# A change to a kernel

A Trainium2 kernel in Tile. Each change is traced through the code before it is run; then its result is given, and at the end why.

## The inputs

From the reference program:

~~~python
kernel_name = 'mk_gnn_preln_d1_gnn_r8_e49cb8'
_drawn_inputs = setup_inputs
def setup_inputs(seed: int=0):
    np.random.seed(seed)
    _w = jnp.asarray
    def _rec_inputs():
        import jax
        import jax.numpy as jnp
        _gk = jax.random.key(seed)
        x = -0.0003713 + 1 * jax.random.normal(jax.random.fold_in(_gk, 1), (6250, 256), jnp.float32)
        src = jax.random.randint(jax.random.fold_in(_gk, 2), (100000,), 0, 6250, jnp.int32)
        dst = jax.random.randint(jax.random.fold_in(_gk, 3), (100000,), 0, 6250, jnp.int32)
        _o = jnp.argsort(dst, stable=True)
        src = src[_o]
        dst = dst[_o]
        return (x, src, dst)
    x, src, dst = _rec_inputs()
    def _L0_gnn_setup():
        import jax, jax.numpy as jnp
        import numpy as np
        N = 6250
        E = 100000
        C = 256
        NOUT = 64
        NL = 4
        def _glorot(key, shape):
            fan_in, fan_out = (shape[-2], shape[-1])
            lim = np.sqrt(6.0 / (fan_in + fan_out)).astype(np.float32)
            return jax.random.uniform(key, shape, jnp.float32, -lim, lim)
        key = jax.random.key(seed)
        ks = jax.random.split(key, 16)
        inp = {'x': jax.random.normal(ks[0], (N, C), jnp.float32), 'src': jax.random.randint(ks[1], (E,), 0, N, jnp.int32), 'dst': jax.random.randint(ks[2], (E,), 0, N, jnp.int32), 'W1s': _glorot(ks[3], (NL - 1, C, C)), 'b1s': jax.random.normal(ks[4], (NL - 1, C), jnp.float32) * 0.01, 'W2s': _glorot(ks[5], (NL - 1, C, C)), 'b2s': jax.random.normal(ks[6], (NL - 1, C), jnp.float32) * 0.01, 'W3s': _glorot(ks[7], (NL - 1, C, C)), 'b3s': jax.random.normal(ks[8], (NL - 1, C), jnp.float32) * 0.01, 'cW1': _glorot(ks[9], (C, C)), 'cb1': jax.random.normal(ks[10], (C,), jnp.float32) * 0.01, 'cW2': _glorot(ks[11], (C, NOUT)), 'cb2': jax.random.normal(ks[12], (NOUT,), jnp.float32) * 0.01, 'cW3': _glorot(ks[13], (NOUT, C)), 'cb3': jax.random.normal(ks[14], (C,), jnp.float32) * 0.01}
        return inp
    _L0_gnn_all = _L0_gnn_setup()
    _L0_gnn_in = {k: v for k, v in _L0_gnn_all.items() if k in ('W1s', 'b1s', 'W2s', 'b2s', 'W3s', 'b3s', 'cW1', 'cb1', 'cW2', 'cb2', 'cW3', 'cb3')}
    del _L0_gnn_all
    return {'x': x, 'src': src, 'dst': dst, 'L0_gnn_W1s': _L0_gnn_in['W1s'], 'L0_gnn_b1s': _L0_gnn_in['b1s'], 'L0_gnn_W2s': _L0_gnn_in['W2s'], 'L0_gnn_b2s': _L0_gnn_in['b2s'], 'L0_gnn_W3s': _L0_gnn_in['W3s'], 'L0_gnn_b3s': _L0_gnn_in['b3s'], 'L0_gnn_cW1': _L0_gnn_in['cW1'], 'L0_gnn_cb1': _L0_gnn_in['cb1'], 'L0_gnn_cW2': _L0_gnn_in['cW2'], 'L0_gnn_cb2': _L0_gnn_in['cb2'], 'L0_gnn_cW3': _L0_gnn_in['cW3'], 'L0_gnn_cb3': _L0_gnn_in['cb3']}
def setup_inputs(seed=0):
    import zlib
    import numpy as np
    out = dict(_drawn_inputs(seed))
    spreads = {}
    factors = {'x': 36.531,
     'L0_gnn_b1s': 64.0,
     'L0_gnn_b2s': 39.015,
     'L0_gnn_b3s': 29.823,
     'L0_gnn_cb1': 200.0,
     'L0_gnn_cb2': 200.0,
     'L0_gnn_cb3': 200.0}
    for name, (base, spread) in spreads.items():
        noise = np.random.default_rng([zlib.crc32(name.encode()), seed]).standard_normal(out[name].shape)
        drawn = base * np.exp(spread * noise) if base else spread * noise
        out[name] = jnp.asarray(drawn.astype(out[name].dtype))
    for name, factor in factors.items():
        out[name] = (out[name] * factor).astype(out[name].dtype)
    return out
~~~

## The kernel

This version passes the check below.

~~~python
from contextlib import ExitStack
import concourse.bass as bass
import concourse.tile as tile
from concourse import mybir
from concourse.masks import make_identity
from concourse._compat import with_exitstack
F32 = mybir.dt.float32
I32 = mybir.dt.int32
U8 = mybir.dt.uint8
AF = mybir.ActivationFunctionType
OP = mybir.AluOpType
PSUM = bass.MemoryType.PSUM
DRAM = bass.MemoryType.DRAM
P = 128
@with_exitstack
def kernel_body(
    ctx: ExitStack,
    tc: tile.TileContext,
    x: bass.AP,
    src: bass.AP,
    dst: bass.AP,
    W1s: bass.AP,
    b1s: bass.AP,
    W2s: bass.AP,
    b2s: bass.AP,
    W3s: bass.AP,
    b3s: bass.AP,
    cW1: bass.AP,
    cb1: bass.AP,
    cW2: bass.AP,
    cb2: bass.AP,
    cW3: bass.AP,
    cb3: bass.AP,
    out: bass.AP,
):
    nc = tc.nc
    N, C = x.shape
    (E,) = src.shape
    NLAYER = W1s.shape[0]
    NOUT = cW2.shape[1]
    EPS = 1e-5
    KC = C // P
    NT = -(-N // P)
    LAST = N - (NT - 1) * P
    EC = -(-E // P)
    NB = NT + 1
    NTILE = (E + NT * (P - 1)) // P
    GR = 16
    NSLOT = -(-(NTILE + 1) // GR) * GR
    AHEAD = 8
    GN = 4
    groups = [(t, min(GN, NT - t)) for t in range(0, NT, GN)]
    const = ctx.enter_context(tc.tile_pool(name="const", bufs=1))
    dram = ctx.enter_context(tc.tile_pool(name="dram", bufs=1, space=DRAM))
    ident = const.tile([P, P], F32, name="ident")
    make_identity(nc, ident)
    iota_lo = const.tile([P, P], F32, name="iota_lo")
    nc.gpsimd.iota(iota_lo, pattern=[[1, P]], base=0, channel_multiplier=0,
                   allow_small_or_imprecise_dtypes=True)
    eps = const.tile([P, 1], F32, name="eps")
    nc.vector.memset(eps, EPS)
    zrow = const.tile([1, C], F32, name="zrow")
    nc.vector.memset(zrow, 0.0)
    acc = const.tile([P, NT * C], F32, name="acc")
    idx = const.tile([P, NSLOT], I32, name="idx")
    lo = const.tile([P, NSLOT], F32, name="lo")
    off = const.tile([1, NSLOT], I32, name="off")
    slots = dram.tile([P * NSLOT, 1], I32, name="slots")
    tables = [dram.tile([N + 1, C], F32, name=f"table{l}") for l in range(NLAYER + 1)]
    for tb in tables:
        nc.scalar.dma_start(out=tb[N:N + 1, :], in_=zrow)
    def rows_io(ap, t0, n, sb, load):
        whole = n if t0 + n < NT or LAST == P else n - 1
        if whole:
            d = ap[t0 * P:(t0 + whole) * P, :].rearrange("(t p) c -> p t c", p=P)
            s = sb[:, :whole, :]
            nc.sync.dma_start(out=s if load else d, in_=d if load else s)
        if whole < n:
            d = ap[(t0 + whole) * P:N, :]
            s = sb[:LAST, whole, :]
            nc.sync.dma_start(out=s if load else d, in_=d if load else s)
    def load_x(pool, t0, n):
        xt = pool.tile([P, GN, C], F32, name="xt", bufs=3)
        if t0 + n == NT and LAST < P:
            nc.vector.memset(xt[:, n - 1, :], 0.0)
        rows_io(x, t0, n, xt, True)
        return xt
    acc3 = acc.rearrange("p (t c) -> p t c", c=C)
    def norm_relu(pool):
        for t0, n in groups:
            xt = load_x(pool, t0, n)
            for i in range(n):
                stats = pool.tile([P, nc.vector.BN_STATS_DIM], F32, name="stats")
                nc.vector.bn_stats(stats, xt[:, i, :])
                mv = pool.tile([P, nc.vector.BN_AGGR_DIM], F32, name="mv")
                nc.vector.bn_aggr(mv, stats)
                std = pool.tile([P, 1], F32, name="std")
                nc.scalar.activation(std, mv[:, 1:2], AF.Sqrt, bias=eps)
                rstd = pool.tile([P, 1], F32, name="rstd")
                nc.vector.reciprocal(rstd, std)
                h = pool.tile([P, C], F32, name="h")
                nc.vector.tensor_scalar(h, xt[:, i, :], mv[:, 0:1], rstd[:, 0:1],
                                        op0=OP.subtract, op1=OP.mult)
                nc.scalar.activation(acc3[:, t0 + i, :], h, AF.Relu)
            rows_io(tables[0], t0, n, acc3[:, t0:t0 + n, :], False)
    with tc.tile_pool(name="prep", bufs=1) as prep, tc.tile_pool(
        name="norm", bufs=2
    ) as norm, tc.tile_pool(
        name="prep_ps", bufs=2, space=PSUM
    ) as pps, tc.tile_pool(name="prep_ps1", bufs=1, space=PSUM) as pps1:
        fill = prep.tile([P, NSLOT], I32, name="fill")
        nc.vector.memset(fill, N * P)
        nc.sync.dma_start(
            out=slots.rearrange("(p t) one -> p (t one)", p=P), in_=fill
        )
        full, rest = divmod(E, EC)
        dst_i = prep.tile([P, EC], I32, name="dst_i")
        nc.vector.memset(dst_i, NT * P)
        src_i = prep.tile([P, EC], I32, name="src_i")
        nc.vector.memset(src_i, N)
        for a, e in ((dst_i, dst), (src_i, src)):
            nc.sync.dma_start(
                out=a[:full, :], in_=e[0:full * EC].rearrange("(p c) -> p c", c=EC)
            )
            if rest:
                nc.sync.dma_start(
                    out=a[full:full + 1, :rest],
                    in_=e[full * EC:E].rearrange("(p c) -> p c", p=1),
                )
        hi_i = prep.tile([P, EC], I32, name="hi_i")
        nc.vector.tensor_scalar(hi_i, dst_i, 7, None, op0=OP.arith_shift_right)
        hi = prep.tile([P, EC], F32, name="hi")
        nc.vector.tensor_copy(hi, hi_i)
        lo_i = prep.tile([P, EC], I32, name="lo_i")
        nc.vector.tensor_scalar(lo_i, dst_i, P - 1, None, op0=OP.bitwise_and)
        packed = prep.tile([P, EC], I32, name="packed")
        nc.vector.tensor_scalar(packed, src_i, 7, None, op0=OP.logical_shift_left)
        nc.vector.tensor_tensor(packed, packed, lo_i, OP.bitwise_or)
        ones = prep.tile([P, P], F32, name="ones")
        nc.vector.memset(ones, 1.0)
        ones_row = prep.tile([P, EC], F32, name="ones_row")
        nc.vector.memset(ones_row, 1.0)
        before_i = prep.tile([P, P], I32, name="before_i")
        nc.gpsimd.iota(before_i, pattern=[[1, P]], base=0, channel_multiplier=-1)
        before = prep.tile([P, P], F32, name="before")
        nc.vector.tensor_scalar(before, before_i, 0.0, None, op0=OP.is_gt)
        iota_t = prep.tile([P, NSLOT], F32, name="iota_t")
        nc.gpsimd.iota(iota_t, pattern=[[1, NSLOT]], base=0, channel_multiplier=0,
                       allow_small_or_imprecise_dtypes=True)
        eq = prep.tile([P, NB, EC], U8, name="eq")
        cnt = prep.tile([P, NB], F32, name="cnt")
        for b in range(NB):
            nc.vector.tensor_scalar(eq[:, b, :], hi, float(b), None, op0=OP.is_equal,
                                    op1=OP.add, accum_out=cnt[:, b:b + 1])
        tot = pps1.tile([P, NB], F32, name="tot")
        nc.tensor.matmul(tot, ones, cnt, start=True, stop=True)
        tiles_i = prep.tile([P, NB], I32, name="tiles_i")
        nc.vector.tensor_scalar(tiles_i, tot, float(P - 1), None, op0=OP.add)
        nc.vector.tensor_scalar(tiles_i, tiles_i, 7, None, op0=OP.arith_shift_right)
        tiles = prep.tile([P, NB], F32, name="tiles")
        nc.vector.tensor_copy(tiles, tiles_i)
        ends = prep.tile([P, NB], F32, name="ends")
        nc.vector.tensor_tensor_scan(ends, ones_row[:, :NB], tiles, 0.0, op0=OP.mult, op1=OP.add)
        base = prep.tile([P, NB], F32, name="base")
        nc.vector.tensor_sub(base, ends, tiles)
        nc.vector.tensor_scalar(base, base, float(P), -1.0, op0=OP.mult, op1=OP.add)
        prior = pps1.tile([P, NB], F32, name="prior")
        nc.tensor.matmul(prior, before, cnt, start=True, stop=True)
        nc.vector.tensor_add(base, base, prior)
        tot_t = pps1.tile([P, 1], F32, name="tot_t")
        nc.tensor.matmul(tot_t[:NB], cnt, ones[:, :1], start=True, stop=True)
        tt_i = prep.tile([P, 1], I32, name="tt_i")
        nc.vector.tensor_scalar(tt_i[:NB], tot_t[:NB], float(P - 1), None, op0=OP.add)
        nc.vector.tensor_scalar(tt_i[:NB], tt_i[:NB], 7, None, op0=OP.arith_shift_right)
        tt = prep.tile([P, 1], F32, name="tt")
        nc.vector.tensor_copy(tt[:NB], tt_i[:NB])
        start_t = pps1.tile([P, 1], F32, name="tot_t")
        nc.tensor.matmul(start_t[:NB], before[:NB, :NB], tt[:NB], start=True, stop=True)
        first = prep.tile([P, 1], F32, name="first")
        nc.vector.tensor_copy(first[:NB], start_t[:NB])
        begun = prep.tile([P, NSLOT], F32, name="begun")
        nc.vector.tensor_scalar(begun[:NT], iota_t[:NT], first[:NT, 0:1], None, op0=OP.is_ge)
        for s in range(0, NSLOT, 512):
            w = min(512, NSLOT - s)
            row = pps1.tile([1, 512], F32, name="row")
            nc.tensor.matmul(row[:, :w], ones[:NT, :1], begun[:NT, s:s + w], start=True, stop=True)
            nc.vector.tensor_scalar(off[:, s:s + w], row[:, :w], -1.0, float(C),
                                    op0=OP.add, op1=OP.mult)
        rank = prep.tile([P, EC], F32, name="rank")
        nc.vector.memset(rank, 0.0)
        for b in range(NB):
            run = pps.tile([P, EC], F32, name="run")
            nc.vector.tensor_tensor_scan(run, ones_row, eq[:, b, :], base[:, b:b + 1],
                                         op0=OP.mult, op1=OP.add)
            nc.vector.copy_predicated(rank, eq[:, b, :], run)
        slot = prep.tile([P, EC], I32, name="slot")
        nc.vector.tensor_copy(slot, rank)
        lane = prep.tile([P, EC], I32, name="lane")
        nc.vector.tensor_scalar(lane, slot, P - 1, None, op0=OP.bitwise_and)
        nc.vector.tensor_scalar(slot, slot, 7, None, op0=OP.arith_shift_right)
        addr = prep.tile([P, EC], I32, name="addr")
        nc.vector.scalar_tensor_tensor(addr, lane, float(NSLOT), slot, op0=OP.mult, op1=OP.add)
        scatters = []
        for c in range(EC):
            st = nc.gpsimd.indirect_dma_start(
                out=slots[:, :],
                out_offset=bass.IndirectOffsetOnAxis(ap=addr[:, c:c + 1], axis=0),
                in_=packed[:, c:c + 1],
                in_offset=None,
            )
            tc.declare_no_dep(st.ins, group="scatter", reason="each edge has a slot of its own")
            tc.add_to_no_dep_group("scatter", st.ins)
            scatters.append(st.ins)
        norm_relu(norm)
        held = prep.tile([P, NSLOT], I32, name="held")
        ld = nc.sync.dma_start(out=held, in_=slots.rearrange("(p t) one -> p (t one)", p=P))
        for st in scatters:
            tc.add_manual_dep(
                ld.ins, st.name,
                mybir.DependencyInfo(mybir.DependencyClass.Sync, mybir.DependencyReason.DATA),
                reason="the scatters don't wait for each other",
            )
        nc.vector.tensor_scalar(idx, held, 7, None, op0=OP.arith_shift_right)
        held_lo = prep.tile([P, NSLOT], I32, name="held_lo")
        nc.vector.tensor_scalar(held_lo, held, P - 1, None, op0=OP.bitwise_and)
        nc.vector.tensor_copy(lo, held_lo)
    wpool = ctx.enter_context(tc.tile_pool(name="weights", bufs=1))
    def load_w(name, ap):
        k = ap.shape[0] // P
        w = wpool.tile([P, k, ap.shape[1]], F32, name=name)
        nc.scalar.dma_start(out=w, in_=ap.rearrange("(k p) n -> p k n", p=P))
        return w
    def load_b(name, ap):
        n = ap.shape[0]
        p = min(n, P)
        t = wpool.tile([p, n // p], F32, name=name)
        with nc.allow_non_contiguous_dma(reason="a bias, by partition"):
            nc.scalar.dma_start(out=t, in_=ap.rearrange("(k p) -> p k", p=p))
        return t
    def load_bcast(name, ap):
        t = wpool.tile([P, C], F32, name=name)
        nc.scalar.dma_start(out=t, in_=bass.AP(tensor=ap.tensor, offset=ap.offset,
                                               ap=[[0, P], [1, C]]))
        return t
    layers = []
    for l in range(NLAYER):
        layers.append((
            load_w(f"w1_{l}", W1s[l]), load_b(f"b1_{l}", b1s[l]),
            load_w(f"w2_{l}", W2s[l]), load_b(f"b2_{l}", b2s[l]),
            load_w(f"w3_{l}", W3s[l]), load_bcast(f"b3_{l}", b3s[l]),
        ))
    cw3 = wpool.tile([NOUT, C], F32, name="cw3")
    nc.scalar.dma_start(out=cw3, in_=cW3)
    head = (load_w("cw1", cW1), load_b("cb1", cb1), load_w("cw2", cW2), load_b("cb2", cb2),
            cw3, load_bcast("cb3", cb3))
    work = ctx.enter_context(tc.tile_pool(name="work", bufs=2))
    gath = ctx.enter_context(tc.tile_pool(name="gath", bufs=24))
    hots = ctx.enter_context(tc.tile_pool(name="hots", bufs=AHEAD + 4))
    ps_e = ctx.enter_context(tc.tile_pool(name="ps_e", bufs=3, space=PSUM))
    ps_m = ctx.enter_context(tc.tile_pool(name="ps_m", bufs=5, space=PSUM))
    def aggregate(table):
        rows, hot, at = {}, {}, {}
        def ready(j):
            rows[j] = gath.tile([P, C], F32, name="rows")
            nc.gpsimd.indirect_dma_start(
                out=rows[j], out_offset=None, in_=table[:, :],
                in_offset=bass.IndirectOffsetOnAxis(ap=idx[:, j:j + 1], axis=0),
            )
            hot[j] = hots.tile([P, P], F32, name="hot")
            nc.vector.tensor_scalar(hot[j], iota_lo, lo[:, j:j + 1], None, op0=OP.is_equal)
        with tc.manual_schedule(engines={mybir.EngineType.DVE}):
            for j in range(AHEAD):
                ready(j)
            for j in range(NTILE):
                if j % GR == 0:
                    _, at = nc.values_load_multi_w_load_instructions(
                        off[0:1, j:j + GR], engines=[mybir.EngineType.DVE],
                        min_val=0, max_val=(NT - 1) * C,
                    )
                if j + AHEAD < NTILE:
                    ready(j + AHEAD)
                sums = ps_e.tile([P, C], F32, name="sums")
                nc.tensor.matmul(sums, hot.pop(j), rows.pop(j), start=True, stop=True)
                dest = acc[:, bass.ds(at[j % GR], C)]
                nc.vector.tensor_tensor(dest, dest, sums, OP.add)
    def dense(hin, k, w, b, m, width, name):
        mc = -(-m // P)
        mp = min(m, P)
        ht = work.tile([P, KC, GN * P], F32, name=name)
        for i in range(mc):
            ps = ps_m.tile([P, GN * P], F32, name="ps")
            for c in range(k):
                nc.tensor.matmul(ps[:mp, :width], w[:, c, i * P:i * P + mp], hin[:, c, :width],
                                 start=(c == 0), stop=(c == k - 1))
            nc.scalar.activation(ht[:mp, i, :width], ps[:mp, :width], AF.Relu, bias=b[:mp, i:i + 1])
        return ht
    def mlp(weights, mid, table):
        w1, b1, w2, b2, w3, b3 = weights
        for t0, n in groups:
            width = n * P
            ht = work.tile([P, KC, GN * P], F32, name="ht")
            for c in range(KC):
                ps = ps_m.tile([P, GN * P], F32, name="ps")
                for i in range(n):
                    nc.tensor.transpose(ps[:, i * P:(i + 1) * P],
                                        acc3[:, t0 + i, c * P:(c + 1) * P], ident)
                nc.vector.tensor_copy(ht[:, c, :width], ps[:, :width])
            h1 = dense(ht, KC, w1, b1, C, width, "h1")
            h2 = dense(h1, KC, w2, b2, mid, width, "h2")
            if table is None:
                xt = load_x(work, t0, n)
                nc.gpsimd.tensor_tensor(xt[:, :n, :], xt[:, :n, :],
                                        b3[:, None, :].to_broadcast([P, n, C]), OP.add)
                o = work.tile([P, GN, C], F32, name="o")
            for i in range(0, n, 2):
                m = min(2, n - i)
                ps = ps_m.tile([P, 2, C], F32, name="ps")
                for q in range(m):
                    cols = slice((i + q) * P, (i + q + 1) * P)
                    if table is None:
                        nc.tensor.matmul(ps[:, q, :], h2[:mid, 0, cols], w3, start=True, stop=True)
                    else:
                        for c in range(KC):
                            nc.tensor.matmul(ps[:, q, :], h2[:, c, cols], w3[:, c, :],
                                             start=(c == 0), stop=(c == KC - 1))
                if table is None:
                    nc.vector.tensor_tensor(o[:, i:i + m, :], ps[:, :m, :], xt[:, i:i + m, :], OP.add)
                else:
                    nc.vector.tensor_tensor(acc3[:, t0 + i:t0 + i + m, :], ps[:, :m, :],
                                            b3[:, None, :].to_broadcast([P, m, C]), OP.add)
            if table is None:
                rows_io(out, t0, n, o, False)
            else:
                rows_io(table, t0, n, acc3[:, t0:t0 + n, :], False)
    for l in range(NLAYER):
        aggregate(tables[l])
        mlp(layers[l], C, tables[l + 1])
    aggregate(tables[NLAYER])
    mlp(head, NOUT, None)
_INS = ['x', 'src', 'dst', 'L0_gnn_W1s', 'L0_gnn_b1s', 'L0_gnn_W2s', 'L0_gnn_b2s', 'L0_gnn_W3s',
        'L0_gnn_b3s', 'L0_gnn_cW1', 'L0_gnn_cb1', 'L0_gnn_cW2', 'L0_gnn_cb2', 'L0_gnn_cW3',
        'L0_gnn_cb3']
_OUT = ((6250, 256), 'float32')
def kernel(**inputs):
    import numpy as _np
    import concourse.bacc as _bacc
    from concourse.bass_utils import run_bass_kernel_spmd as _run
    nc = _bacc.Bacc("TRN2", target_bir_lowering=False, num_devices=1)
    arrays, args = {}, []
    for name in _INS:
        a = _np.ascontiguousarray(inputs[name])
        arrays[f"in_{name}_dram"] = a
        args.append(nc.dram_tensor(f"in_{name}_dram", a.shape, mybir.dt.from_np(a.dtype), kind="ExternalInput").ap())
    shape, dtype = _OUT
    args.append(nc.dram_tensor("out_0_dram", shape, mybir.dt.from_np(_np.dtype(dtype)), kind="ExternalOutput").ap())
    with tile.TileContext(nc) as tc:
        kernel_body(tc, *args)
    r = _run(nc, [arrays], core_ids=[0])
    return r.results[0]["out_0_dram"]
~~~

## The check

Each version is built for the chip and then run in the instruction-level simulator with its race detector on. The run must end, and the outputs must be finite and agree with the reference within bounds. A version can fail by a data race, a semaphore race, a deadlock, NaN or inf, wrong values, a read of memory that it has not written, or a refusal by the build. The simulator fills memory that was never written with NaN and refuses most reads of bytes that still belong to an earlier tile. Tile gives a tile its slot at its first write; tiles of one tag take their slots in the order in which the code first writes them, while other ready work may be reordered; a deadlock over slots is found when the kernel is built.

## Change 1, to the kernel above

~~~diff
--- before.py
+++ after.py
@@ -7,13 +7,14 @@
 F32 = mybir.dt.float32
 I32 = mybir.dt.int32
 U8 = mybir.dt.uint8
+F32R = mybir.dt.float32r
 AF = mybir.ActivationFunctionType
 OP = mybir.AluOpType
 PSUM = bass.MemoryType.PSUM
 DRAM = bass.MemoryType.DRAM
 P = 128
 @with_exitstack
-def kernel_body(
+def any_edges(
     ctx: ExitStack,
     tc: tile.TileContext,
     x: bass.AP,
@@ -337,6 +338,403 @@
         mlp(layers[l], C, tables[l + 1])
     aggregate(tables[NLAYER])
     mlp(head, NOUT, None)
+@with_exitstack
+def sorted_edges(
+    ctx: ExitStack,
+    tc: tile.TileContext,
+    starts: bass.AP,
+    bases: bass.AP,
+    T: int,
+    x: bass.AP,
+    src: bass.AP,
+    dst: bass.AP,
+    W1s: bass.AP,
+    b1s: bass.AP,
+    W2s: bass.AP,
+    b2s: bass.AP,
+    W3s: bass.AP,
+    b3s: bass.AP,
+    cW1: bass.AP,
+    cb1: bass.AP,
+    cW2: bass.AP,
+    cb2: bass.AP,
+    cW3: bass.AP,
+    cb3: bass.AP,
+    out: bass.AP,
+):
+    nc = tc.nc
+    N, C = x.shape
+    (E,) = src.shape
+    NLAYER = W1s.shape[0]
+    NOUT = cW2.shape[1]
+    EPS = 1e-5
+    KC = C // P
+    NT = -(-N // P)
+    LAST = N - (NT - 1) * P
+    GN = 4
+    groups = [(t, min(GN, NT - t)) for t in range(0, NT, GN)]
+    NQ = starts.shape[1]
+    PW = NT // NQ * T
+    const = ctx.enter_context(tc.tile_pool(name="const", bufs=1))
+    dram = ctx.enter_context(tc.tile_pool(name="dram", bufs=1, space=DRAM))
+    work = ctx.enter_context(tc.tile_pool(name="work", bufs=2))
+    gath = ctx.enter_context(tc.tile_pool(name="gath", bufs=16))
+    ps_e = ctx.enter_context(tc.tile_pool(name="ps_e", bufs=2, space=PSUM))
+    ps_t = ctx.enter_context(tc.tile_pool(name="ps_t", bufs=2, space=PSUM))
+    ps_m = ctx.enter_context(tc.tile_pool(name="ps_m", bufs=3, space=PSUM))
+    ident = const.tile([P, P], F32, name="ident")
+    make_identity(nc, ident)
+    cols = const.tile([P, P], F32, name="cols")
+    nc.gpsimd.iota(cols, pattern=[[1, P]], base=0, channel_multiplier=0,
+                   allow_small_or_imprecise_dtypes=True)
+    eps = const.tile([P, 1], F32, name="eps")
+    nc.vector.memset(eps, EPS)
+    acc = const.tile([P, NT, C], F32, name="acc")
+    idx = const.tile([P, NT * T], I32, name="idx")
+    rel = const.tile([P, NT * T], F32, name="rel")
+    tables = [dram.tile([N, C], F32, name=f"table{l}") for l in range(NLAYER + 1)]
+    def rows_io(ap, t0, n, sb, load):
+        whole = n if t0 + n < NT or LAST == P else n - 1
+        if whole:
+            d = ap[t0 * P:(t0 + whole) * P, :].rearrange("(t p) c -> p t c", p=P)
+            s = sb[:, :whole, :]
+            nc.sync.dma_start(out=s if load else d, in_=d if load else s)
+        if whole < n:
+            d = ap[(t0 + whole) * P:N, :]
+            s = sb[:LAST, whole, :]
+            nc.sync.dma_start(out=s if load else d, in_=d if load else s)
+    def load_x(t0, n):
+        xt = work.tile([P, GN, C], F32, name="xt", bufs=3)
+        if t0 + n == NT and LAST < P:
+            nc.vector.memset(xt[:, n - 1, :], 0.0)
+        rows_io(x, t0, n, xt, True)
+        return xt
+    def windows():
+        wd = work.tile([P, NQ, P], I32, name="wd", bufs=1)
+        ws = work.tile([P, NQ, P], I32, name="ws", bufs=1)
+        for q in range(NQ):
+            for w, e in ((wd, dst), (ws, src)):
+                nc.gpsimd.indirect_dma_start(
+                    out=w[:PW, q, :], out_offset=None, in_=e.rearrange("(o e) -> o e", o=1),
+                    in_offset=bass.IndirectOffsetOnAxis(ap=starts[:PW, q:q + 1], axis=1),
+                )
+        fd = work.tile([P, NQ, P], F32, name="fd", bufs=1)
+        fs = work.tile([P, NQ, P], F32, name="fs", bufs=1)
+        for q in range(NQ):
+            nc.vector.tensor_copy(fd[:PW, q, :], wd[:PW, q, :])
+            nc.vector.tensor_scalar(fd[:PW, q, :], fd[:PW, q, :], bases[:PW, q:q + 1], None,
+                                    op0=OP.subtract)
+            nc.vector.tensor_copy(fs[:PW, q, :], ws[:PW, q, :])
+        for f, o in ((fd, rel), (fs, idx)):
+            for q0 in range(0, NQ, 4):
+                n = min(4, NQ - q0)
+                ps = ps_t.tile([P, 512], F32, name="pt")
+                for q in range(n):
+                    nc.tensor.transpose(ps[:, q * PW:(q + 1) * PW], f[:PW, q0 + q, :],
+                                        ident[:PW, :PW])
+                nc.vector.tensor_copy(o[:, q0 * PW:(q0 + n) * PW], ps[:, :n * PW])
+    def norm_relu():
+        for t0, n in groups:
+            xt = load_x(t0, n)
+            mv = work.tile([P, GN, nc.vector.BN_AGGR_DIM], F32, name="mv")
+            for i in range(n):
+                stats = work.tile([P, nc.vector.BN_STATS_DIM], F32, name="stats")
+                nc.vector.bn_stats(stats, xt[:, i, :])
+                nc.vector.bn_aggr(mv[:, i, :], stats)
+            std = work.tile([P, GN], F32, name="std")
+            nc.scalar.activation(std[:, :n], mv[:, :n, 1], AF.Sqrt, bias=eps)
+            rstd = work.tile([P, GN], F32, name="rstd")
+            nc.vector.reciprocal(rstd[:, :n], std[:, :n])
+            for i in range(n):
+                h = work.tile([P, C], F32, name="h", bufs=4)
+                nc.vector.tensor_scalar(h, xt[:, i, :], mv[:, i, 0:1], rstd[:, i:i + 1],
+                                        op0=OP.subtract, op1=OP.mult)
+                nc.scalar.activation(acc[:, t0 + i, :], h, AF.Relu)
+            rows_io(tables[0], t0, n, acc[:, t0:t0 + n, :], False)
+    def load_w(name, ap, pool=const, **kw):
+        k = ap.shape[0] // P
+        w = pool.tile([P, k, ap.shape[1]], F32, name=name, **kw)
+        nc.scalar.dma_start(out=w, in_=ap.rearrange("(k p) n -> p k n", p=P))
+        return w
+    def load_b(name, ap, pool=const, **kw):
+        n = ap.shape[0]
+        p = min(n, P)
+        t = pool.tile([p, n // p], F32, name=name, **kw)
+        with nc.allow_non_contiguous_dma(reason="a bias, by partition"):
+            nc.scalar.dma_start(out=t, in_=ap.rearrange("(k p) -> p k", p=p))
+        return t
+    def fused(name, w3_ap, b3_ap, w1_ap):
+        w3 = load_w("w3", w3_ap, work)
+        w1 = load_w("w1n", w1_ap, work)
+        b3 = load_b("b3", b3_ap, work)
+        w3t = work.tile([P, KC, C], F32, name="w3t")
+        for k in range(KC):
+            ps = ps_t.tile([P, 512], F32, name="pt")
+            for i in range(KC):
+                nc.tensor.transpose(ps[:, i * P:(i + 1) * P], w3[:, i, k * P:(k + 1) * P], ident)
+            nc.vector.tensor_copy(w3t[:, k, :], ps[:, :C])
+        b3b = work.tile([P, KC, P], F32, name="b3b")
+        nc.vector.tensor_copy(b3b, b3[:, :, None].to_broadcast([P, KC, P]))
+        w = const.tile([P, KC, C], F32, name=f"w31_{name}")
+        row = const.tile([P, C], F32, name=f"row_{name}")
+        for i in range(KC + 1):
+            ps = ps_t.tile([P, 512], F32, name="pt")
+            for k in range(KC):
+                left = w3t[:, k, i * P:(i + 1) * P] if i < KC else b3b[:, k, :]
+                nc.tensor.matmul(ps[:, :C], left, w1[:, k, :], start=(k == 0), stop=(k == KC - 1))
+            nc.vector.tensor_copy(w[:, i, :] if i < KC else row, ps[:, :C])
+        return w, row
+    def dense(hin, k, w, b, m, width, name):
+        mc = -(-m // P)
+        mp = min(m, P)
+        ht = work.tile([P, KC, GN * P], F32, name=name)
+        for i in range(mc):
+            ps = ps_m.tile([P, GN * P], F32, name="ps")
+            for c in range(k):
+                nc.tensor.matmul(ps[:mp, :width], w[:, c, i * P:i * P + mp], hin[:, c, :width],
+                                 start=(c == 0), stop=(c == k - 1))
+            nc.scalar.activation(ht[:mp, i, :width], ps[:mp, :width], AF.Relu, bias=b[:mp, i:i + 1])
+        return ht
+    def sum_tiles(b, table, sums, after):
+        for k in range(0, T, 2):
+            j = b * T + k
+            rows = gath.tile([P, 2, C], F32, name="rows")
+            for q in range(2):
+                nc.gpsimd.indirect_dma_start(
+                    out=rows[:, q, :], out_offset=None, in_=table[:, :],
+                    in_offset=bass.IndirectOffsetOnAxis(ap=idx[:, j + q:j + q + 1], axis=0),
+                )
+            hot = work.tile([P, 2, P], F32R, name="hot", bufs=4)
+            nc.vector.tensor_tensor(hot, cols[:, None, :].to_broadcast([P, 2, P]),
+                                    rel[:, j:j + 2, None].to_broadcast([P, 2, P]), OP.is_equal)
+            hi = work.tile([P, 2, C], F32R, name="hi", bufs=4)
+            nc.scalar.copy(hi, rows)
+            lo = work.tile([P, 2, C], F32R, name="lo", bufs=4)
+            nc.vector.tensor_tensor(lo, rows, hi, OP.subtract)
+            for q in range(2):
+                for part in (hi, lo):
+                    nc.tensor.matmul(sums, hot[:, q, :], part[:, q, :],
+                                     start=(k + q == 0 and part is hi),
+                                     stop=(k + q == T - 1 and part is lo))
+            if k == 2:
+                after()
+    def layer(l, table, nxt, w1, b1, w2, b2, mid, w3, row):
+        waiting = []
+        def after():
+            while waiting:
+                waiting.pop(0)()
+        def rest(t0, n, pt):
+            width = n * P
+            h1 = work.tile([P, KC, GN * P], F32, name="h1")
+            for c in range(KC):
+                if w1 is None:
+                    nc.scalar.activation(h1[:, c, :width], pt[c][:, :width], AF.Relu,
+                                         bias=b1[:, c:c + 1])
+                else:
+                    nc.scalar.copy(h1[:, c, :width], pt[c][:, :width])
+            if w1 is not None:
+                h1 = dense(h1, KC, w1, b1, C, width, "h1b")
+            h2 = dense(h1, KC, w2, b2, mid, width, "h2")
+            if nxt is None:
+                xt = load_x(t0, n)
+                nc.vector.tensor_tensor(xt[:, :n, :], xt[:, :n, :],
+                                        row[:, None, :].to_broadcast([P, n, C]), OP.add)
+                o = work.tile([P, GN, C], F32, name="o")
+            for i in range(0, n, 2):
+                m = min(2, n - i)
+                ps = ps_m.tile([P, 2, C], F32, name="ps")
+                for q in range(m):
+                    at = slice((i + q) * P, (i + q + 1) * P)
+                    if nxt is None:
+                        nc.tensor.matmul(ps[:, q, :], h2[:mid, 0, at], w3, start=True, stop=True)
+                    else:
+                        for c in range(KC):
+                            nc.tensor.matmul(ps[:, q, :], h2[:, c, at], w3[:, c, :],
+                                             start=(c == 0), stop=(c == KC - 1))
+                if nxt is None:
+                    nc.vector.tensor_tensor(o[:, i:i + m, :], ps[:, :m, :], xt[:, i:i + m, :], OP.add)
+                else:
+                    nc.vector.tensor_tensor(acc[:, t0 + i:t0 + i + m, :], ps[:, :m, :],
+                                            row[:, None, :].to_broadcast([P, m, C]), OP.add)
+            if nxt is None:
+                rows_io(out, t0, n, o, False)
+            else:
+                rows_io(nxt, t0, n, acc[:, t0:t0 + n, :], False)
+        def own(b, i, sums, pt):
+            u = work.tile([P, C], F32, name="u")
+            nc.vector.tensor_tensor(u, sums, acc[:, b, :], OP.add)
+            for c in range(KC):
+                nc.tensor.transpose(pt[c][:, i * P:(i + 1) * P], u[:, c * P:(c + 1) * P], ident)
+        for t0, n in groups:
+            pt = [ps_t.tile([P, GN * P], F32, name="pt") for _ in range(KC)]
+            for i in range(n):
+                sums = ps_e.tile([P, C], F32, name="sums")
+                sum_tiles(t0 + i, table, sums, after)
+                waiting.append(lambda b=t0 + i, i=i, sums=sums, pt=pt: own(b, i, sums, pt))
+            waiting.append(lambda t0=t0, n=n, pt=pt: rest(t0, n, pt))
+        after()
+    with tc.manual_schedule():
+        windows()
+        norm_relu()
+        w1 = load_w("w1_0", W1s[0])
+        b1 = [load_b(f"b1_{l}", b1s[l]) for l in range(NLAYER)] + [load_b("cb1", cb1)]
+        w2 = [load_w(f"w2_{l}", W2s[l]) for l in range(NLAYER)] + [load_w("cw2", cW2)]
+        b2 = [load_b(f"b2_{l}", b2s[l]) for l in range(NLAYER)] + [load_b("cb2", cb2)]
+        w3 = [fused(f"{l}", W3s[l], b3s[l], W1s[l + 1] if l + 1 < NLAYER else cW1)
+              for l in range(NLAYER)]
+        cw3 = const.tile([NOUT, C], F32, name="cw3")
+        nc.scalar.dma_start(out=cw3, in_=cW3)
+        cb3r = const.tile([P, C], F32, name="cb3r")
+        nc.scalar.dma_start(out=cb3r, in_=bass.AP(tensor=cb3.tensor, offset=cb3.offset,
+                                                  ap=[[0, P], [1, C]]))
+        for l in range(NLAYER):
+            layer(l, tables[l], tables[l + 1], w1 if l == 0 else None, b1[l], w2[l], b2[l], C,
+                  *w3[l])
+        layer(NLAYER, tables[NLAYER], None, None, b1[NLAYER], w2[NLAYER], b2[NLAYER], NOUT,
+              cw3, cb3r)
+@with_exitstack
+def kernel_body(
+    ctx: ExitStack,
+    tc: tile.TileContext,
+    x: bass.AP,
+    src: bass.AP,
+    dst: bass.AP,
+    W1s: bass.AP,
+    b1s: bass.AP,
+    W2s: bass.AP,
+    b2s: bass.AP,
+    W3s: bass.AP,
+    b3s: bass.AP,
+    cW1: bass.AP,
+    cb1: bass.AP,
+    cW2: bass.AP,
+    cb2: bass.AP,
+    cW3: bass.AP,
+    cb3: bass.AP,
+    out: bass.AP,
+):
+    nc = tc.nc
+    N, C = x.shape
+    (E,) = src.shape
+    NT = -(-N // P)
+    T = 18
+    NQ = 7
+    BQ = NT // NQ
+    PW = BQ * T
+    EC = -(-E // P)
+    EB = -(-E // P)
+    assert NT == NQ * BQ and PW <= P and NT < P
+    keep = ctx.enter_context(tc.tile_pool(name="keep", bufs=1))
+    starts = keep.tile([P, NQ], I32, name="starts")
+    bases = keep.tile([P, NQ], F32, name="bases")
+    good = keep.tile([1, 1], I32, name="good")
+    with tc.tile_pool(name="look", bufs=1) as look, tc.tile_pool(
+        name="look_ps", bufs=1, space=PSUM
+    ) as pps:
+        FAR = 1 << 20
+        run = look.tile([P, EC + 1], I32, name="run")
+        nc.vector.memset(run, FAR)
+        firsts_i = look.tile([1, EB], I32, name="firsts_i")
+        with nc.allow_non_contiguous_dma(reason="each tile's first destination"):
+            nc.sync.dma_start(out=firsts_i, in_=bass.AP(tensor=dst.tensor, offset=dst.offset,
+                                                        ap=[[0, 1], [P, EB]]))
+        full = (E - 1) // EC
+        nc.sync.dma_start(out=run[:full, :], in_=bass.AP(tensor=dst.tensor, offset=dst.offset,
+                                                         ap=[[EC, full], [1, EC + 1]]))
+        nc.sync.dma_start(out=run[full:full + 1, :E - full * EC],
+                          in_=dst[full * EC:E].rearrange("(o e) -> o e", o=1))
+        ident = look.tile([P, P], F32, name="ident")
+        make_identity(nc, ident)
+        ones = look.tile([P, P], F32, name="ones")
+        nc.vector.memset(ones, 1.0)
+        firsts = look.tile([1, EB], F32, name="firsts")
+        nc.vector.tensor_copy(firsts, firsts_i)
+        low_i = look.tile([P, 1], I32, name="low_i")
+        nc.gpsimd.iota(low_i, pattern=[[0, 1]], base=0, channel_multiplier=P)
+        low = look.tile([P, 1], F32, name="low")
+        nc.vector.tensor_copy(low, low_i)
+        NS = NT + 1
+        half = look.tile([P, 2], F32, name="half")
+        junk = look.tile([P, EB], F32, name="junk")
+        for h in range(2):
+            e0, e1 = h * (EB // 2), EB // 2 if h == 0 else EB
+            ps = pps.tile([P, 512], F32, name=f"ps{h}")
+            nc.tensor.matmul(ps[:NS, :e1 - e0], ones[0:1, :NS], firsts[:, e0:e1],
+                             start=True, stop=True)
+            nc.vector.tensor_scalar(junk[:NS, e0:e1], ps[:NS, :e1 - e0], low[:NS, 0:1], None,
+                                    op0=OP.is_lt, op1=OP.add, accum_out=half[:NS, h:h + 1])
+        at = look.tile([P, 1], F32, name="at")
+        nc.vector.tensor_tensor(at[:NS], half[:NS, 0:1], half[:NS, 1:2], OP.add)
+        nc.vector.tensor_scalar(at[:NS], at[:NS], -1.0, float(P), op0=OP.add, op1=OP.mult)
+        nc.vector.tensor_scalar(at[:NS], at[:NS], 0.0, float(E - P), op0=OP.max, op1=OP.min)
+        at_i = look.tile([P, 1], I32, name="at_i")
+        nc.vector.tensor_copy(at_i[:NS], at[:NS])
+        near_i = look.tile([P, P], I32, name="near_i")
+        nc.gpsimd.indirect_dma_start(
+            out=near_i[:NS, :], out_offset=None, in_=dst.rearrange("(o e) -> o e", o=1),
+            in_offset=bass.IndirectOffsetOnAxis(ap=at_i[:NS, 0:1], axis=1),
+        )
+        near = look.tile([P, P], F32, name="near")
+        nc.vector.tensor_copy(near[:NS], near_i[:NS])
+        less = look.tile([P, 1], F32, name="less")
+        nc.vector.tensor_scalar(junk[:NS, :P], near[:NS], low[:NS, 0:1], None,
+                                op0=OP.is_lt, op1=OP.add, accum_out=less[:NS])
+        nc.vector.tensor_tensor(at[:NS], at[:NS], less[:NS], OP.add)
+        wrong = look.tile([P, 2], F32, name="wrong")
+        nc.vector.memset(wrong, 0.0)
+        runf = look.tile([P, EC + 1], F32, name="runf")
+        nc.vector.tensor_copy(runf, run)
+        down = look.tile([P, EC], F32, name="down")
+        nc.vector.tensor_tensor(down, runf[:, 1:EC + 1], runf[:, :EC], OP.is_lt)
+        nc.vector.tensor_reduce(wrong[:, 0:1], down, axis=mybir.AxisListType.X, op=OP.max)
+        step = look.tile([P, NT], F32, name="step")
+        nc.vector.tensor_tensor(step[:NS], ident[:NS, 1:NS], ident[:NS, :NT], OP.subtract)
+        size = pps.tile([P, 1], F32, name="size")
+        nc.tensor.matmul(size[:NT], step[:NS, :], at[:NS], start=True, stop=True)
+        nc.vector.tensor_scalar(wrong[:NT, 1:2], size[:NT], float(T * P), None, op0=OP.is_gt)
+        bad = pps.tile([1, 2], F32, name="bad")
+        nc.tensor.matmul(bad, ones[:, 0:1], wrong, start=True, stop=True)
+        total = look.tile([1, 1], F32, name="total")
+        nc.vector.tensor_reduce(total, bad, axis=mybir.AxisListType.X, op=OP.add)
+        nc.vector.tensor_scalar(good, total, 0.0, None, op0=OP.is_equal)
+        sel_i = look.tile([P, PW], I32, name="sel_i")
+        nc.gpsimd.iota(sel_i, pattern=[[1, PW]], base=0, channel_multiplier=-T)
+        col_i = look.tile([P, NQ], I32, name="col_i")
+        nc.gpsimd.iota(col_i, pattern=[[-BQ, NQ]], base=0, channel_multiplier=1)
+        sel = look.tile([P, NQ, PW], F32, name="sel")
+        own = look.tile([P, NQ], F32, name="own")
+        own2 = look.tile([P, NQ], F32, name="own2")
+        nc.vector.tensor_scalar(own, col_i, 0.0, None, op0=OP.is_ge)
+        nc.vector.tensor_scalar(own2, col_i, float(BQ - 1), None, op0=OP.is_le)
+        nc.vector.tensor_tensor(own, own, own2, OP.mult)
+        some = look.tile([P, PW], F32, name="some")
+        ps = pps.tile([P, 2, NQ], F32, name="spread")
+        both = look.tile([P, 2, NQ], F32, name="both")
+        for q in range(NQ):
+            lo_p = -q * BQ * T
+            nc.vector.tensor_scalar(sel[:, q, :], sel_i, float(lo_p), None, op0=OP.is_ge)
+            nc.vector.tensor_scalar(some, sel_i, float(lo_p + T - 1), None, op0=OP.is_le)
+            nc.vector.tensor_tensor(sel[:, q, :], sel[:, q, :], some, OP.mult)
+            nc.vector.tensor_tensor(both[:, 0, q:q + 1], own[:, q:q + 1], at, OP.mult)
+            nc.vector.tensor_tensor(both[:, 1, q:q + 1], own[:, q:q + 1], low, OP.mult)
+            nc.tensor.matmul(ps[:PW, :, q], sel[:NT, q, :], both[:NT, :, q], start=True, stop=True)
+        spread = look.tile([P, 2, NQ], F32, name="spread_s")
+        nc.vector.tensor_copy(spread[:PW], ps[:PW])
+        nc.vector.tensor_copy(bases[:PW], spread[:PW, 1, :])
+        part_i = look.tile([P, NQ], I32, name="part_i")
+        nc.gpsimd.iota(part_i, pattern=[[BQ * P * T, NQ]], base=0, channel_multiplier=P)
+        part = look.tile([P, NQ], F32, name="part")
+        nc.vector.tensor_copy(part, part_i)
+        nc.vector.scalar_tensor_tensor(part[:PW], bases[:PW], float(-T), part[:PW],
+                                       op0=OP.mult, op1=OP.add)
+        nc.vector.tensor_tensor(part[:PW], part[:PW], spread[:PW, 0, :], OP.add)
+        nc.vector.tensor_scalar(starts[:PW], part[:PW], float(E - P), None, op0=OP.min)
+        sorted_ok = nc.values_load(good[0:1, 0:1], min_val=0, max_val=1)
+    rest = (x, src, dst, W1s, b1s, W2s, b2s, W3s, b3s, cW1, cb1, cW2, cb2, cW3, cb3, out)
+    with tc.If(sorted_ok == 1) as branch:
+        sorted_edges(tc, starts, bases, T, *rest)
+    with branch.Else():
+        any_edges(tc, *rest)
 _INS = ['x', 'src', 'dst', 'L0_gnn_W1s', 'L0_gnn_b1s', 'L0_gnn_W2s', 'L0_gnn_b2s', 'L0_gnn_W3s',
         'L0_gnn_b3s', 'L0_gnn_cW1', 'L0_gnn_cb1', 'L0_gnn_cW2', 'L0_gnn_cb2', 'L0_gnn_cW3',
         'L0_gnn_cb3']
~~~

### Trace

1. The diff, hunk by hunk.
   - The first hunk adds `F32R` and renames the old body `any_edges`.
   - `sorted_edges` is new. It has pools const, work, gath (16), ps_e (2), ps_t (2) and ps_m (3); windowed edge loads; W3·W1 fused between layers; and a hi/lo float32r split for the sums.
   - `kernel_body` is new. Pool `keep` holds `starts`, `bases` and `good`. Pool `look` holds `at`, `half`, `near`, `both`, `sel` and others, and `look_ps` holds ps0, ps1, size, bad and spread. It ends in `tc.If`/`Else`.

2. Shapes. N = 6250 gives NT = 49 and LAST = 106. T = 18, NQ = 7, BQ = 7, PW = 126. EC = EB = 782 and NS = 50. The assert holds: 49 = 7·7, 126 ≤ 128, 49 < 128.

3. Initial loads in `look`.
   - The last element of `firsts_i` is dst[781·128] = dst[99968], in range.
   - `full` = 99999 // 782 = 127. Row 126 ends at element 98532 + 782 = 99314. Row 127 takes 100000 − 99314 = 686 elements, and the rest stays at FAR from the memset.
   - All of `run` is therefore written before `runf` reads it.

4. Block boundaries.
   - Both halves are 391 columns wide, inside one bank of 512. `half[:NS]` receives the counts.
   - `at[:NS]` becomes (count − 1)·128, clamped to 0..99872, then the count below `low` in a 128-wide window is added.
   - Block 0: count 0, -128 clamps to 0, `less` = 0, so at = 0. Middle block 24: the coarse position plus `less` gives the exact lower bound. Entry 49: low = 6272, count 782, clamp to 99872, plus 128 gives 100000. The values are right on partitions 0..49.

5. Which branch runs? dst is sorted by the argsort, so `down` is zero. `size[m]` = at[m+1] − at[m] averages 2048 with a spread near 45, below 18·128 = 2304. `good` should be 1 and `sorted_edges` runs.

6. Who writes `at` before each read?
   - Its writers are `nc.vector.tensor_tensor(at[:NS], half[:NS, 0:1], half[:NS, 1:2], OP.add)`, two `tensor_scalar` lines on `at[:NS]`, and the add of `less[:NS]`. No memset of `at` exists. Partitions 50..127 are never written.
   - The earlier readers slice: `at_i[:NS], at[:NS]` and the matmul with `at[:NS]`.
   - In the q loop stands `nc.vector.tensor_tensor(both[:, 0, q:q + 1], own[:, q:q + 1], at, OP.mult)`. Here `at` is the whole [128, 1] tile. On q = 0, q = 3 and q = 6 alike, partitions 50..127 are read, 78 lanes that hold the NaN fill.

7. Does the mask `own` close this? `own` is 0 for those partitions, since p − 7q lies in 0..6 only up to p = 48. The instruction still reads the bytes, and 0·NaN is NaN, so `both[50:, 0, q]` would become NaN if the read went through. The following matmul takes `both[:NT, :, q]`, so the NaN would not travel on. The slice protects the result but not the read. This read of unwritten SBUF happens in the prelude, on every schedule and for every input.

8. The same question for the neighbours.
   - `low` is written in full from the iota, and `own`, `own2`, `sel`, `some` and `part` are full.
   - `spread[:PW]`, `bases[:PW]` and `starts[:PW]` are written and read over the same 126 partitions.
   - `wrong` is memset before the [:NT] write. `near[:NS]` is sliced on both sides. Only `at` is uncovered.

9. Window positions. part = 128·(p + 126q) − 18·bases + at = at[b] + 128k. The last line is `nc.vector.tensor_scalar(starts[:PW], part[:PW], float(E - P), None, op0=OP.min)`.
   - In a middle block, windows past the block's end load destinations of the next block; `rel` is ≥ 128 and the one-hot is zero.
   - Block 48 holds about 106·16 = 1696 edges, so at[48] ≈ 98304. k = 12 starts at 99840; k = 13 would start at 99968 and is clamped to 99872, as are k = 14..17.
   - Does anything mask the repeats? `windows()` only subtracts `bases`, and those destinations lie in block 48, so `hot` matches each time. Edges from 99872 on are added five or six times. About the last eight nodes get wrong sums in all four layers. This is a second fault, of values.

10. Space in `sorted_edges`, with 32-byte padding.
    - const: 1056 (ident, cols, eps) + 50176 + 7104 (idx, rel) + 2048 + 128 + 6144 + 512 + 128 + 6144 + 3072 + 2048 = 78560.
    - work: xt 12288, wd/ws/fd/fs 14336, small statistics 256, h 4096, w3 and w1n 8192, b3 64, w3t 4096, b3b 2048, h1/h1b/h2 24576, o 8192, hot 4096, hi and lo 16384, u 2048 = 100672.
    - gath: 32768. keep: 96. The total is 212096, against about 208 KiB. It fits by about 700 bytes.
    - PSUM is 2 + 2 + 3 = 7 banks, and `look_ps` takes 5 and is closed.

11. Slots in `layer`. `sums` of block b is consumed by `own` in block b+1 at k = 2, before block b+2 needs its slot. A group's two `pt` tiles are consumed by `rest`, which runs in the next group's first block; the next `pt` write is in its second block, issued later. The 2-slot tags do not close a cycle.

12. Fusion. The table after layer l holds h2·W3·W1next + b3·W1next. Summing neighbours and self is linear, so the following activation with only b1 is right. In the sums, hi + lo restores the rows, and the start flag is set only at k + q = 0 on `hi`. The Trainium skill's PSUM page says the first matmul clears the written bits and the rest accumulate, which this order meets. `hot`, `hi` and `lo` share one dtype.

13. Weighing. Two faults stand. The read of `at` on partitions 50..127 is certain and comes in the prelude, before any layer. The repeated tail windows would give wrong values only at the end of a run. The unwritten read is forecast as met first; should it go unreported because its NaN lanes are dropped, wrong values follow.

Verdict before the run: it reads memory that it has not written, or goes out of bounds (chance of passing: 4 in 100).

### Result

The version read memory that it had not written, or went out of bounds.

~~~text
RuntimeError: Attempt to read data for sbuf tensor at_94 (id: 18) accessed memory that's partially uninitialized
~~~

## Trying a fix

Step 6 found it: `at_94` is `at`, written on `[:NS]` but read whole by the `both[:, 0, q:q + 1]` product. The repair slices that product to `[:NT]`, all the matmul reads. Step 9's repeated tail windows need masking too; `late` keeps the clamp distance.

~~~diff
--- before.py
+++ after.py
@@ -345,4 +345,5 @@
     starts: bass.AP,
     bases: bass.AP,
+    late: bass.AP,
     T: int,
     x: bass.AP,
@@ -425,4 +426,8 @@
             nc.vector.tensor_scalar(fd[:PW, q, :], fd[:PW, q, :], bases[:PW, q:q + 1], None,
                                     op0=OP.subtract)
+            nc.vector.tensor_scalar(fs[:PW, q, :], cols[:PW, :], late[:PW, q:q + 1], None,
+                                    op0=OP.is_lt)
+            nc.vector.scalar_tensor_tensor(fd[:PW, q, :], fs[:PW, q, :], float(1 << 20),
+                                           fd[:PW, q, :], op0=OP.mult, op1=OP.add)
             nc.vector.tensor_copy(fs[:PW, q, :], ws[:PW, q, :])
         for f, o in ((fd, rel), (fs, idx)):
@@ -628,4 +633,5 @@
     starts = keep.tile([P, NQ], I32, name="starts")
     bases = keep.tile([P, NQ], F32, name="bases")
+    late = keep.tile([P, NQ], F32, name="late")
     good = keep.tile([1, 1], I32, name="good")
     with tc.tile_pool(name="look", bufs=1) as look, tc.tile_pool(
@@ -716,5 +722,5 @@
             nc.vector.tensor_scalar(some, sel_i, float(lo_p + T - 1), None, op0=OP.is_le)
             nc.vector.tensor_tensor(sel[:, q, :], sel[:, q, :], some, OP.mult)
-            nc.vector.tensor_tensor(both[:, 0, q:q + 1], own[:, q:q + 1], at, OP.mult)
+            nc.vector.tensor_tensor(both[:NT, 0, q:q + 1], own[:NT, q:q + 1], at[:NT], OP.mult)
             nc.vector.tensor_tensor(both[:, 1, q:q + 1], own[:, q:q + 1], low, OP.mult)
             nc.tensor.matmul(ps[:PW, :, q], sel[:NT, q, :], both[:NT, :, q], start=True, stop=True)
@@ -730,8 +736,9 @@
         nc.vector.tensor_tensor(part[:PW], part[:PW], spread[:PW, 0, :], OP.add)
         nc.vector.tensor_scalar(starts[:PW], part[:PW], float(E - P), None, op0=OP.min)
+        nc.vector.tensor_scalar(late[:PW], part[:PW], float(P - E), None, op0=OP.add)
         sorted_ok = nc.values_load(good[0:1, 0:1], min_val=0, max_val=1)
     rest = (x, src, dst, W1s, b1s, W2s, b2s, W3s, b3s, cW1, cb1, cW2, cb2, cW3, cb3, out)
     with tc.If(sorted_ok == 1) as branch:
-        sorted_edges(tc, starts, bases, T, *rest)
+        sorted_edges(tc, starts, bases, late, T, *rest)
     with branch.Else():
         any_edges(tc, *rest)
~~~

The product now reads only written partitions 0..48. At the tail, a column below `late` gets 2^20 added to `rel`, so `hot` drops it; for k = 13 only the last 32 columns stay, and later windows drop out. `fs` serves as mask scratch before its copy, so only `late` adds 32 bytes, within step 10's margin. Faults in the unrun layers, in schedule or precision, remain the main risk. Chance of passing: 77 in 100.

The patched version passed the check.

The pass confirms that the `at` slice cures the fault for the check, with no added order and nothing of the change given up; the patched version was not run on a chip. The `late` mask went in with it, so no run tested either alone. "for k = 13 only the last 32 columns stay" holds only for `at[48]` = 98304, which step 9 gives as an approximation. No other place needs mending.

## Why change 1 failed

The deciding rule comes from the stated check: a `nc.vector` instruction's read of bytes never written is refused, even where the other factor is zero and the lanes reach no result. Before the change nothing like it stood here: `any_edges` writes `tt[:NB]` and `first[:NB]` and reads them no wider.

The repeated tail windows have a rule of their own. A clamp on a load's start keeps the load in bounds but fetches elements again, and a sum over windows needs those masked.

The unwritten read would not harm a chip, since the only reader of `both` takes `both[:NT, :, q]` (not run).

On a chip. Only the checker objects to this; by the code and the pages no harm to the result on a chip follows (not run).

The trace in hindsight. The forecast was right. Step 6 decided it, and step 7 rightly held that the mask `own` does not excuse the read.

One slip: step 11 says "the next `pt` write is in its second block". The last group holds only block 48, whose write comes in the closing `after()`. The order it argues for still holds.

The other numbers recount: 78 lanes, at[49] = 100000, five clamped windows for the estimated at[48], 212096 bytes.

The failing run stopped before the second fault of step 9 could show. It stands by the code alone: no run had the slice without the mask. Unlike the unwritten read, it would give wrong sums on a chip too (not run). The message is the simulator's, so the build had already accepted the space and the slots of steps 10 and 11. The patched version ran to its end within the bounds, which also settles the float32r sums of step 12 for this check.

To carry over. When new code computes a tile only on a slice of its partitions, compare every later operand of that tile with the slice written. A zero mask multiplied in, or a narrower slice taken afterwards, does not make the full-height read a read of written bytes. When a start offset is clamped, ask as well what keeps the elements fetched again from being counted again.
